# Hybrid transformer stack with decay, causal and sparse attention and expert layers

A Trainium2 kernel in raw Bass, and a series of changes to it. Each change is traced through the code, then its result is given.

The activations stay in `x_sb` as 32 tiles of 128 rows, and each layer is a series of blocks in which every engine runs its own stream. Layer norm takes statistics on the vector engine, a square root on the scalar engine and transposes on the tensor engine. Attention walks `G * B` steps: the tensor engine computes first scores for the next step's row maxima in three PSUM banks, second scores in four banks and value sums in bank 7, while the vector engine biases scores and takes maxima and the scalar engine applies Exp. Expert layers route, then run up and down products. Within a block, cross-engine order comes from `Signal` objects: a semaphore with a running base, which `sig` raises to 1 once and to which every wait adds its own count.

## The inputs

The reference program's inputs, by name, type and shape:

~~~text
L0_attn_a_x: float32 [4, 1024, 128]
L0_attn_a_w_qkv: float32 [128, 384]
L0_attn_a_w_out: float32 [128, 128]
L0_attn_a_b_out: float32 [128]
L0_attn_b_Wq: float32 [128, 128]
L0_attn_b_bq: float32 [128]
L0_attn_b_Wk: float32 [128, 128]
L0_attn_b_bk: float32 [128]
L0_attn_b_Wv: float32 [128, 128]
L0_attn_b_bv: float32 [128]
L0_attn_b_Wo: float32 [128, 128]
L0_attn_b_bo: float32 [128]
L0_attn_b_decay_params: float32 [16, 2]
L0_attn_b_mix_weights: float32 [16, 2]
L0_ffn_router_w: float32 [128, 8]
L0_ffn_w_in: float32 [8, 128, 128]
L0_ffn_b_in: float32 [8, 128]
L0_ffn_w_out: float32 [8, 128, 128]
L0_ffn_b_out: float32 [8, 128]
L1_attn_a_Wqkv: float32 [384, 128]
L1_attn_a_bqkv: float32 [384]
L1_attn_a_Wgate: float32 [128, 128]
L1_attn_a_bgate: float32 [128]
L1_attn_a_Wout: float32 [128, 128]
L1_attn_a_bout: float32 [128]
L1_attn_a_pos_bias: float32 [68, 16]
L1_attn_a_offsets: int32 [68]
L1_attn_b_qw: float32 [128, 128]
L1_attn_b_kw: float32 [128, 128]
L1_attn_b_vw: float32 [128, 128]
L1_attn_b_ow: float32 [128, 128]
L1_ffn_router_w: float32 [128, 8]
L1_ffn_w1: float32 [8, 128, 128]
L1_ffn_w2: float32 [8, 128, 128]
L1_ffn_shared_gate_up: float32 [128, 256]
L1_ffn_shared_down: float32 [128, 128]
L1_ffn_shared_gate_w: float32 [128, 1]
~~~

## The kernel

This version passes the check below. Parts that the changes do not touch are left out, as marked.

~~~python
import concourse.bass as bass
from concourse import mybir
from contextlib import ExitStack
fp32 = mybir.dt.float32
bf16 = mybir.dt.bfloat16
i32 = mybir.dt.int32
ALU = mybir.AluOpType
ACT = mybir.ActivationFunctionType
AX = mybir.AxisListType
B, T, D = 4, 1024, 128
H, HD = 16, 8
E = 8
P = 128
TILES = B * T // P
TPB = T // P
CH = 512
TPC = CH // P
NCH = B * T // CH
G, GH = 4, 4
PARTS = 3
ROWS = PARTS * PARTS * HD
VW = HD + 1
NEG = -1.0e30
SCALE = float(HD) ** -0.5
EPS = 1e-5
LN_D = 32
NOFF = 68
TABX = 1920
ROWX = TABX + 127
class Signal:
    def __init__(self, sem):
        self.sem, self.base = sem, 1
    def __call__(self, n):
        return self.sem, self.base + n
    def close(self, total):
        self.base += total
def hybrid_program(nc, t, out):
    ctx = ExitStack()
    with ctx:
        used = {}
        def sb(name, shape, dt=fp32, where=ctx):
            used[name] = used.get(name, 0) + 1
            name += f"_{used[name]}" if used[name] > 1 else ""
            return where.enter_context(nc.sbuf_tensor(name, shape, dt))
        def dram(name, shape, dt=fp32):
            return nc.dram_tensor(name, shape, dt, kind="Internal").ap()
        signals = {}
        def sig(name):
            if name not in signals:
                signals[name] = Signal(ctx.enter_context(nc.semaphore(name)))
                nc.sync.sem_inc(signals[name].sem, 1)
            return signals[name]
        x_sb = sb("x_sb", [P, TILES + TPC, D])
        stats = sb("stats", [P, TILES, 6])
        meanvar = sb("meanvar", [P, TILES + TPC, 2])
        rstd = sb("rstd", [P, TILES + TPC])
        ident = sb("ident", [P, P])
        eps = sb("eps", [P, 1])
        xn = sb("xn", [P, 2, TPC, D])
        xTc = sb("xTc", [P, 2, CH])
        V_sb = sb("V_sb", [P, B, G, TPB, GH * VW])
        bank = [ctx.enter_context(nc.psum_tensor(f"bank{i}", [P, CH], fp32)) for i in range(8)]
        q3_d = dram("q3_d", [G * B, PARTS, LN_D * T], bf16)
        k3_d = dram("k3_d", [G * B, PARTS, LN_D * T], bf16)
        ol_d = dram("ol_d", [G * B * GH, VW, T])
        rl_d = dram("rl_d", [G * B * GH, T])
        decay_d = dram("decay_d", [H, ROWX])
        bias_d = dram("bias_d", [H, T + 127])
        biasr_d = dram("biasr_d", [H, T + 127])
        decay_t = dram("decay_t", [H, P, TABX])
        bias_t = dram("bias_t", [H, P, T])
        biasr_t = dram("biasr_t", [H, P, T])
        tables_made = sig("tables_made")
        def at(ap, offset, dims):
            return bass.AP(ap.tensor, offset, dims)
        def prologue():
            W = T + 127
            with ExitStack() as mem:
# ... lines 79 to 111 left out
                LOADS = 10
# ... lines 113 to 133 left out
                def _(pool):
                    nc.gpsimd.memset(three[:], 1.0).then_inc(three_set.sem, 1)
                    nc.gpsimd.memset(V_sb[:], 1.0).then_inc(filled.sem, 1)
                    nc.gpsimd.memset(x_sb[:, TILES:TILES + TPC, :], 0.0).then_inc(filled.sem, 1)
                    nc.gpsimd.memset(meanvar[:, TILES:TILES + TPC, :], 0.0).then_inc(filled.sem, 1)
                    nc.gpsimd.memset(rstd[:, TILES:TILES + TPC], 1.0).then_inc(filled.sem, 1)
                    nc.gpsimd.memset(eps[:], EPS).then_inc(filled.sem, 1)
                @block.vector
                def _(v):
                    done = [0]
                    def step(ins):
                        done[0] += 1
                        ins.then_inc(vstep.sem, 1)
                        v.wait_ge(*vstep(done[0]))
                    v.wait_ge(*loaded(16 * LOADS))
                    step(nc.vector.tensor_scalar(clip[:], clip[:], 0.01, 0.9999, ALU.max, ALU.min))
# ... lines 150 to 165 left out
                    for r in range(2):
                        for c, (a, b) in enumerate(cuts):
                            k = r * len(cuts) + c
                            v.wait_ge(*sums(k + 1))
                            nc.vector.tensor_copy(count[:, r, a:b], bank[k][0:H, 0:b - a])
# ... lines 171 to 179 left out
                    step(nc.vector.tensor_scalar(flag[:], count[:], 0.5, NEG, ALU.is_lt, ALU.mult))
                    nc.vector.tensor_tensor(row[:], lse[:], flag[:], ALU.add).then_inc(rows_ready.sem, 1)
                @block.scalar
                def _(act):
                    act.wait_ge(*clipped(1))
                    nc.scalar.activation(lndp[:], clip[:], ACT.Ln).then_inc(logs.sem, 1)
                    nc.scalar.activation(mix_exp[:], mixes[:], ACT.Exp, bias=mix_nmax[:, 0:1]).then_inc(mixexp.sem, 1)
                    act.wait_ge(*biasmax(1))
                    nc.scalar.activation(pexp[:], pbT[:], ACT.Exp, bias=pb_nmax[:, 0:1]).then_inc(pbexp.sem, 1)
                    act.wait_ge(*logs(1))
                    for n in range(2):
                        nc.scalar.activation(power[:, n, :], dist[:], ACT.Exp, scale=lndp[:, n:n + 1]).then_inc(powers.sem, 1)
                    act.wait_ge(*esum_ready(1))
                    nc.scalar.activation(lse[:], esum[:], ACT.Ln).then_inc(lse_done.sem, 1)
                @block.tensor
                def _(pe):
                    pe.wait_ge(*loaded(16 * LOADS))
                    pe.wait_ge(*pbexp(1))
                    nc.tensor.transpose(bank[7][0:NOFF, 0:H], pexp[:], ident[0:H, 0:H]).then_inc(pexpT.sem, 1)
                    pe.wait_ge(*hot_ready(2))
                    for r in range(2):
                        for c, (a, b) in enumerate(cuts):
                            nc.tensor.matmul(bank[r * len(cuts) + c][0:96, 0:b - a], three[:], hot[:, r, a:b],
                                             start=True, stop=True).then_inc(sums.sem, 1)
        def norm_signals():
            return {n: sig("ln_" + n) for n in ("stats", "aggr", "std", "rstd", "norm", "transposed", "copied")}
        def close_norm(s):
            for n, total in (("stats", TILES // TPC), ("aggr", 1), ("std", 1), ("rstd", 1),
                             ("norm", NCH + 1), ("transposed", NCH + 1), ("copied", NCH + 1)):
                s[n].close(total)
        def vector_statistics(v, s):
            with v.Fori(0, TILES // TPC) as c:
                for k in range(TPC):
                    ins = nc.vector.bn_stats(stats[:, bass.ds(c * TPC + k, 1), :], x_sb[:, bass.ds(c * TPC + k, 1), :])
                ins.then_inc(s["stats"].sem, 1)
            v.wait_ge(*s["stats"](TILES // TPC))
            for n in range(TILES):
                ins = nc.vector.bn_aggr(meanvar[:, n, :], stats[:, n, :])
            ins.then_inc(s["aggr"].sem, 1)
            v.wait_ge(*s["std"](1))
            nc.vector.reciprocal(rstd[:, 0:TILES], rstd[:, 0:TILES]).then_inc(s["rstd"].sem, 1)
            v.wait_ge(*s["rstd"](1))
        def scalar_statistics(act, s):
            act.wait_ge(*s["aggr"](1))
            nc.scalar.activation(rstd[:, 0:TILES], meanvar[:, 0:TILES, 1], ACT.Sqrt,
                                 bias=eps[:, 0:1]).then_inc(s["std"].sem, 1)
        def vector_normalise(v, s, c, slot):
            v.wait_ge(*s["transposed"](c - 1 if not isinstance(c, int) or c > 1 else 0))
            for k in range(TPC):
                tile = c * TPC + k
                ins = nc.vector.tensor_scalar(
                    xn[:, slot, k, :], x_sb[:, tile, :] if isinstance(c, int) else x_sb[:, bass.ds(tile, 1), :],
                    meanvar[:, tile, 0:1] if isinstance(c, int) else meanvar[:, bass.ds(tile, 1), 0],
                    rstd[:, tile:tile + 1] if isinstance(c, int) else rstd[:, bass.ds(tile, 1)],
                    ALU.subtract, ALU.mult)
            ins.then_inc(s["norm"].sem, 1)
        def tensor_transpose(pe, s, c, slot):
            pe.wait_ge(*s["norm"](c + 1))
            pe.wait_ge(*s["copied"](c))
            for k in range(TPC):
                ins = nc.tensor.transpose(bank[0][:, k * P:(k + 1) * P], xn[:, slot, k, :], ident[:])
            ins.then_inc(s["transposed"].sem, 1)
        def project(cfg):
            rope, biased, gated = cfg["rope"], cfg["biased"], cfg["gated"]
            NQ = 4 if rope else 2
            with ExitStack() as mem:
                w = sb("w", [P, cfg["nw"], P], where=mem)
                b_qk = sb("b_qk", [P, 3], where=mem)
                b_q = sb("b_q", [P, 1], where=mem)
                b_v = sb("b_v", [P, P], where=mem)
                turn = sb("turn", [P, 4, T], where=mem) if rope else None
                full = sb("full", [P, 2, CH], where=mem)
                direct = sb("direct", [P, 2, CH], where=mem) if rope else None
                partner = sb("partner", [P, 2, CH], where=mem) if rope else None
# ... lines 254 to 264 left out
                def v_slot(b, half, k):
                    flat = V_sb[:, :, :, :, :].rearrange("p b g n c -> p b (g n c)")
                    tile = flat[:, bass.ds(b, 1), :].rearrange("p b (g n h d) -> p b g n h d", g=G, n=TPB, h=GH)
                    return tile[:, 0, :, half * TPC + k, :, 0:HD]
                block = mem.enter_context(nc.Block())
                nloads = 1 + 2 * biased + rope
                @block.sync
                def _(sp):
                    sp.dma_start(w[:], cfg["w"].rearrange("p (n f) -> p n f", f=P)).then_inc(loaded.sem, 16)
# ... lines 274 to 276 left out
                    if rope:
                        sp.dma_start(turn[:], t["turn"].rearrange("p (n f) -> p n f", f=T)).then_inc(loaded.sem, 16)
                    with sp.Fori(0, B) as b:
                        for half in range(2):
                            for n, dst in enumerate((q3_d, k3_d)):
# ... lines 282 to 315 left out
                def _(act):
                    scalar_statistics(act, ln)
                    def copy_transposed(c, slot):
                        act.wait_ge(*ln["transposed"](c + 1))
                        if not isinstance(c, int):
                            act.wait_ge(*(g_made if gated else v_made)(c - 1))
                        nc.scalar.activation(xTc[:, slot, :], bank[0][:], ACT.Copy).then_inc(ln["copied"].sem, 1)
                    act.wait_ge(*loaded(16 * nloads))
                    if biased:
                        act.wait_ge(*scaled(1))
                    copy_transposed(0, 0)
                    with act.Fori(0, B) as b:
                        for half in range(2):
                            c = b * 2 + half
                            copy_transposed(c + 1, 1 - half)
                            for n in range(2):
# ... lines 332 to 344 left out
                                act.wait_ge(*stored[half](b * (16 * 2 * G)))
                                nc.scalar.activation(split[:, half, n, 0, :], full[:, n, :], ACT.Copy).then_inc(hi_ready.sem, 1)
                            if not biased:
                                act.wait_ge(*v_made(c + 1))
# ... lines 349 to 357 left out
                def _(v):
# ... lines 359 to 363 left out
                    with v.Fori(0, B) as b:
                        for half in range(2):
# ... lines 366 to 382 left out
                            for n in range(2):
                                m = 2 * c + n
                                v.wait_ge(*hi_ready(m + 1))
                                nc.vector.tensor_tensor(rest[:, n, 0, :], full[:, n, :], split[:, half, n, 0, :],
                                                        ALU.subtract).then_inc(r_ready.sem, 1)
                                v.wait_ge(*r_ready(m + 1))
# ... lines 389 to 392 left out
                if rope:
                    @block.gpsimd
                    def _(pool):
                        with pool.Fori(0, B) as b:
                            for half in range(2):
                                c = b * 2 + half
                                for n in range(2):
                                    pool.wait_ge(*turned(2 * c + n + 1))
                                    pool.wait_ge(*r_ready(2 * c))
                                    nc.gpsimd.tensor_tensor(full[:, n, :], direct[:, n, :], partner[:, n, :],
                                                            ALU.add).then_inc(f_ready.sem, 1)
            close_norm(ln)
# ... lines 405 to 411 left out
        def attend(cfg):
            kind = cfg["kind"]
            full = kind == "decay"
            adds = kind == "sparse"
            STEPS = G * B
            def key_tiles(I):
                if full:
                    return list(range(TPB))
                return [0] + [j for j in range(TPC * I, TPC * (I + 1)) if j] + list(range(1, TPC * I))
            units = [(I, j, 0 if full else max(0, P * j - CH * I)) for I in range(T // CH) for j in key_tiles(I)]
            U = len(units)
            chunk_end = [u == U - 1 or units[u + 1][0] != units[u][0] for u in range(U)]
            diagonal = [] if kind != "causal" else [u for u, (I, j, q0) in enumerate(units) if j >= TPC * I]
            parts = [(h, i, m, min(CH, (T if full else P * (i + 1)) - CH * m))
                     for i in range(TPB) for h in range(GH) for m in range(T // CH) if full or P * (i + 1) > CH * m]
            NP = len(parts)
            UM = U - 2
            wide = [CH - q0 for I, j, q0 in units[:UM] for h in range(GH)]
            slot_end, n = [], 0
            for k in range(len(wide)):
                due = sum(wide[:k + 1]) * sum(p[3] for p in parts) / sum(wide)
                while n < NP and sum(p[3] for p in parts[:n + 1]) <= due + 1e-6:
                    n += 1
                slot_end.append(n)
            assert n == NP
            def slot(u, h):
                k = u * GH + h
                return range(slot_end[k - 1] if k else 0, slot_end[k]) if u < UM else range(0)
            MW = TABX if full else T
            with ExitStack() as mem:
                QA = [sb(f"QA{i}", [ROWS + 1, GH, T], bf16, where=mem) for i in range(B)]
                KA = [sb(f"KA{i}", [ROWS + 1, GH, T], bf16, where=mem) for i in range(B)]
                Vt = [sb(f"Vt{i}", [P, TPB, GH * VW], where=mem) for i in range(B)]
                Ex = sb("Ex", [P, 2, GH, CH], where=mem)
                Ov = sb("Ov", [P, T // CH, CH], where=mem)
                mx = sb("mx", [P, GH * TPB, 2], where=mem)
                nmax = sb("nmax", [P, GH * TPB], where=mem)
                nrow = sb("nrow", [GH * TPB, P], bf16, where=mem)
                waste = sb("waste", [P, 2, CH], bf16, where=mem)
                ntab = GH if kind != "causal" else 1
                tab_f = sb("tab_f", [P, 1, MW], where=mem) if kind != "causal" else None
                tab_m = sb("tab_m", [P, ntab, MW], bf16, where=mem)
                tab_e = sb("tab_e", [P, GH, MW], where=mem) if kind != "causal" else None
                pick = sb("pick", [ROWS + 1, P], bf16, where=mem) if full else None
                ready = [sig(f"at_operands{i}") for i in range(B)]
                once = sig("at_constants")
                filled = sig("at_filled")
                tabf, tabm, tabe = sig("at_row_table"), sig("at_max_table"), sig("at_exp_table")
                m_scores, m_taken = sig("at_first_scores"), sig("at_maxima")
                m_seen, d_seen = sig("at_first_scores_seen"), sig("at_diagonal_seen")
                n_ready, n_turned, n_copied, n_stored = (sig("at_negated"), sig("at_negated_turned"),
                                                         sig("at_negated_copied"), sig("at_negated_stored"))
                scores, biased, lowered, exped, masked = (sig("at_scores"), sig("at_scores_biased"),
                                                          sig("at_scores_lowered"), sig("at_exp"), sig("at_masked"))
                summed, o_out, o_stored = sig("at_values_summed"), sig("at_output_copied"), [sig("at_output_stored0"), sig("at_output_stored1")]
                block = mem.enter_context(nc.Block())
                NLOAD = 2 + PARTS
                NONCE = B + (kind == "causal") + full
                S_BANKS, M_BANKS, O_BANK = (0, 1, 2, 3), (4, 5, 6), 7
                def step_of(g, b):
                    return g * B + b
                def over_steps(eng, body):
                    with eng.Fori(0, G - 1) as g:
                        for b in range(B):
                            body(g, b, False)
                    for b in range(B):
                        body(G - 1, b, b == B - 1)
                @block.sync
                def _(sp):
                    def load(g, b):
                        it = step_of(g, b)
                        base = it * (PARTS * LN_D * T)
                        sp.dma_start(QA[b][0:ROWS, :, :], at(q3_d, base, [[0, PARTS], [GH * T, PARTS * HD], [1, GH * T]])).then_inc(ready[b].sem, 16)
                        for r in range(PARTS):
                            sp.dma_start(KA[b][r * PARTS * HD:(r + 1) * PARTS * HD, :, :],
                                         at(k3_d, base + r * (LN_D * T), [[0, PARTS], [GH * T, HD], [1, GH * T]])).then_inc(ready[b].sem, 16)
                        flat = V_sb[:, b, :, :, :].rearrange("p g n c -> p g (n c)")
                        sp.dma_start(Vt[b][:, :, :].rearrange("p n c -> p (n c)"),
                                     flat[:, g, :] if isinstance(g, int) else flat[:, bass.ds(g, 1), :]).then_inc(ready[b].sem, 16)
                    if kind == "causal":
                        sp.dma_start(tab_m[:, 0, :], t["causal"]).then_inc(once.sem, 16)
                    for i in range(B):
                        sp.dma_start(KA[i][ROWS:ROWS + 1, :, :], t["ones"]).then_inc(once.sem, 16)
                    if full:
                        sp.dma_start(pick[:], t["pick"]).then_inc(once.sem, 16)
                    def load_tab_m(g):
                        for h in range(GH):
                            n = g * GH + h
                            sp.wait_ge(*tabm(n))
                            sp.dma_start(tab_f[:, 0, :], at(decay_t if full else biasr_t, n * (P * MW),
                                                            [[MW, P], [1, MW]])).then_inc(tabf.sem, 16)
                    def load_tab_e(g):
                        for h in range(GH):
                            if not isinstance(g, int) or g > 0:
                                sp.wait_ge(*biased(g * (B * U * GH)))
                            sp.dma_start(tab_e[:, h, :], at(decay_t if full else bias_t, (g * GH + h) * (P * MW),
                                                            [[MW, P], [1, MW]])).then_inc(tabe.sem, 16)
                    def store_row(b, it):
                        sp.wait_ge(*n_copied(it + 1))
                        sp.dma_start(QA[b][ROWS:ROWS + 1, :, :], nrow[:]).then_inc(n_stored.sem, 16)
# ... lines 512 to 519 left out
                    store_row(0, 0)
                    def body(g, b, last):
                        it = step_of(g, b)
                        more = not (isinstance(g, int) and g == G - 1)
                        def stores(I):
                            sp.wait_ge(*o_out(it * 2 + I + 1))
                            for h in range(GH):
                                sp.dma_start(at(ol_d, it * (GH * VW * T) + (h * VW * T + I * CH), [[T, VW], [1, CH]]),
                                             Ov[32 * h:32 * h + VW, I, :]).then_inc(o_stored[I].sem, 16)
# ... lines 529 to 542 left out
                def _(pe):
                    def first_scores(g, b, some):
                        it = step_of(g, b)
                        for n in some:
                            h, i, m, width = parts[n]
                            pe.wait_ge(*m_taken(it * NP + max(0, n - 2)))
                            nc.tensor.matmul(bank[M_BANKS[n % 3]][:, 0:width], QA[b][0:ROWS, h, i * P:(i + 1) * P],
                                             KA[b][0:ROWS, h, m * CH:m * CH + width], start=True,
                                             stop=True).then_inc(m_scores.sem, 1)
                    def turn_maxima(it):
                        pe.wait_ge(*n_ready(it + 1))
                        nc.tensor.transpose(bank[M_BANKS[0]][0:GH * TPB, 0:P], nmax[:], ident[:]).then_inc(n_turned.sem, 1)
                    def values(g, b, u):
                        it = step_of(g, b)
                        I, j, q0 = units[u]
                        pe.wait_ge(*exped((it * U + u + 1) * GH))
                        if u in diagonal:
                            pe.wait_ge(*masked(it * len(diagonal) + diagonal.index(u) + 1))
                        first = u == 0 or chunk_end[u - 1]
                        if first:
                            pe.wait_ge(*o_out(it * 2 + I))
                        for h in range(GH):
                            ins = nc.tensor.matmul(bank[O_BANK][32 * h:32 * h + VW, q0:CH],
                                                   Vt[b][:, j, h * VW:(h + 1) * VW], Ex[:, u % 2, h, 0:CH - q0],
                                                   start=first, stop=chunk_end[u])
                        ins.then_inc(summed.sem, 1)
                    def second_scores(g, b, u, h):
                        it = step_of(g, b)
                        I, j, q0 = units[u]
                        n = (it * U + u) * GH + h
                        pe.wait_ge(*exped(n - GH + 1 if b > 0 or u > 0 else n - h))
                        nc.tensor.matmul(bank[S_BANKS[h]][:, 0:CH - q0],
                                         KA[b][0:ROWS + (not full), h, j * P:(j + 1) * P],
                                         QA[b][0:ROWS + (not full), h, I * CH + q0:(I + 1) * CH],
                                         start=True, stop=True).then_inc(scores.sem, 1)
                    def lower_scores(g, b, u, h):
                        it = step_of(g, b)
                        I, j, q0 = units[u]
                        pe.wait_ge(*biased((it * U + u) * GH + h + 1))
                        nc.tensor.matmul(bank[S_BANKS[h]][:, :], pick[:], QA[b][0:ROWS + 1, h, I * CH:(I + 1) * CH],
                                         start=False, stop=True, skip_group_check=True).then_inc(lowered.sem, 1)
                    pe.wait_ge(*once(16 * NONCE))
                    pe.wait_ge(*ready[0](16 * NLOAD))
                    first_scores(0, 0, range(NP))
                    turn_maxima(0)
                    def body(g, b, last):
                        it = step_of(g, b)
                        nb = (b + 1) % B
                        ng = g + 1 if nb == 0 else g
                        pe.wait_ge(*n_stored(16 * (it + 1)))
                        pe.wait_ge(*filled(1))
                        if not last:
                            pe.wait_ge(*ready[nb]((ng + 1) * (16 * NLOAD)))
                        for u in range(U):
                            for h in range(GH):
                                second_scores(g, b, u, h)
                                if not last:
                                    first_scores(ng, nb, slot(u, h))
                                if full and h > 0:
                                    lower_scores(g, b, u, h - 1)
                            if full:
                                lower_scores(g, b, u, GH - 1)
                            if u > 0:
                                values(g, b, u - 1)
                            if not last and u == UM:
                                turn_maxima(it + 1)
                        values(g, b, U - 1)
                    over_steps(pe, body)
                @block.scalar
                def _(act):
                    def copy_row(it):
                        act.wait_ge(*n_turned(it + 1))
                        if not (isinstance(it, int) and it == 0):
                            act.wait_ge(*n_stored(16 * it))
                        nc.scalar.activation(nrow[:], bank[M_BANKS[0]][0:GH * TPB, 0:P], ACT.Copy).then_inc(n_copied.sem, 1)
                    copy_row(0)
                    def copy_output(it, I):
                        act.wait_ge(*summed(it * U + max(n for n, x in enumerate(units) if x[0] == I) + 1))
                        if not (isinstance(it, int) and it == 0):
                            act.wait_ge(*o_stored[I](it * (16 * GH)))
                        nc.scalar.activation(Ov[:, I, :], bank[O_BANK][:], ACT.Copy).then_inc(o_out.sem, 1)
                    def body(g, b, last):
                        it = step_of(g, b)
                        for u in range(U):
                            I, j, q0 = units[u]
                            for h in range(GH):
                                n = (it * U + u) * GH + h
                                act.wait_ge(*(scores if kind == "causal" else lowered if full else biased)(n + 1))
                                if h == 0 and b + u > 0:
                                    act.wait_ge(*summed(it * U + u - 1))
                                elif h == 0:
                                    act.wait_ge(*summed(it * U))
                                nc.scalar.activation(Ex[:, u % 2, h, 0:CH - q0], bank[S_BANKS[h]][:, 0:CH - q0],
                                                     ACT.Exp).then_inc(exped.sem, 1)
                            if u > 0 and chunk_end[u - 1]:
                                copy_output(it, 0)
                            if not last and u == UM:
                                copy_row(it + 1)
                        copy_output(it, 1)
                    over_steps(act, body)
                @block.vector
                def _(v):
# ... lines 645 to 649 left out
                    def convert_tables(g):
                        for h in range(GH):
                            n = g * GH + h
                            v.wait_ge(*tabf(16 * (n + 1)))
                            nc.vector.tensor_copy(tab_m[:, h, :], tab_f[:, 0, :]).then_inc(tabm.sem, 1)
                        v.wait_ge(*tabm(g * GH + GH))
                    def maxima(it, some):
                        for n in some:
                            h, i, m, width = parts[n]
                            if not (isinstance(it, int) and it == 0 and n < 2):
                                v.wait_ge(*m_taken(it * NP + n - 1))
                            v.wait_ge(*m_scores(it * NP + n + 1))
                            v.sem_inc(m_seen.sem, 1)
                            c0 = CH * m + (TPB - 1 - i) * P
                            tab = tab_m[:, h if kind != "causal" else 0, c0:c0 + width]
# ... lines 665 to 668 left out
                    def negate(it):
                        v.wait_ge(*m_taken((it + 1) * NP))
                        if not (isinstance(it, int) and it == 0):
                            v.wait_ge(*n_turned(it))
                        nc.vector.tensor_reduce(nmax[:], mx[:], AX.X, ALU.max, negate=True).then_inc(n_ready.sem, 1)
# ... lines 674 to 676 left out
                    negate(0)
                    def body(g, b, last):
                        it = step_of(g, b)
                        nb = (b + 1) % B
# ... lines 681 to 685 left out
                        for u in range(U):
                            I, j, q0 = units[u]
                            c0 = CH * I + q0 - P * j + (TABX - T if full else 0)
                            for h in range(GH):
                                if kind != "causal":
                                    v.wait_ge(*scores((it * U + u) * GH + h + 1))
                                    s = bank[S_BANKS[h]][:, 0:CH - q0]
                                    nc.vector.tensor_tensor(s, s, tab_e[:, h, c0:c0 + CH - q0],
                                                            ALU.mult if full else ALU.add).then_inc(biased.sem, 1)
                                if not last:
                                    maxima(it + 1, slot(u, h))
# ... lines 697 to 699 left out
                if diagonal:
                    @block.gpsimd
                    def _(pool):
                        def body(g, b, last):
                            it = step_of(g, b)
                            for k, u in enumerate(diagonal):
                                pool.wait_ge(*exped((it * U + u + 1) * GH))
                                pool.sem_inc(d_seen.sem, 1)
                                tile = Ex[:, u % 2, :, 0:P]
                                nc.gpsimd.affine_select(out=tile, in_=tile, compare_op=ALU.is_ge, fill=0.0, base=0,
                                                        pattern=[[0, GH], [1, P]], channel_multiplier=-1).then_inc(masked.sem, 1)
                        over_steps(pool, body)
# ... lines 712 to 722 left out
        def finish_attention(cfg):
            gated, biased = cfg["gated"], cfg["out_biased"]
            with ExitStack() as mem:
# ... lines 726 to 729 left out
                O = sb("O", [P, 2, T], where=mem)
                R = sb("R", [P, 2, T], where=mem)
                N = sb("N", [P, 2, T], where=mem)
# ... lines 733 to 738 left out
                NL = 1 + biased
# ... lines 740 to 781 left out
                    def _(pool):
                        pool.wait_ge(*loaded(16 * NL))
                        for c in range(NCH):
                            dst = x_sb[:, c * TPC:(c + 1) * TPC, :]
                            nc.gpsimd.tensor_tensor(dst, dst, b_o[:, :].unsqueeze(1).to_broadcast([P, TPC, D]),
                                                    ALU.add).then_inc(bias_added.sem, 1)
# ... lines 788 to 805 left out
        def route(cfg, mem_xT, weight):
            shared = cfg["shared"]
            NR = E + shared
            with ExitStack() as mem:
# ... lines 810 to 824 left out
                def _(sp):
                    sp.dma_start(w_r[:], cfg["w_r"]).then_inc(loaded.sem, 16)
                    sp.dma_start(number[:], t["number"].partition_broadcast(P)).then_inc(loaded.sem, 16)
# ... lines 828 to 842 left out
                def _(act):
                    scalar_statistics(act, ln)
                    def copy_transposed(c, slot):
                        act.wait_ge(*ln["transposed"](c + 1))
                        if not isinstance(c, int):
                            act.wait_ge(*made(c - 1))
                            act.wait_ge(*xT_kept(c - 1))
                        nc.scalar.activation(xTc[:, slot, :], bank[0][:], ACT.Copy).then_inc(ln["copied"].sem, 1)
                    copy_transposed(0, 0)
                    with act.Fori(0, NCH // 2) as cc:
                        for half in range(2):
                            c = cc * 2 + half
                            copy_transposed(c + 1, 1 - half)
                            act.wait_ge(*ln["copied"](c + 1))
                            nc.scalar.activation(mem_xT[:, bass.ds(c * CH, CH)], xTc[:, half, :], ACT.Copy).then_inc(xT_kept.sem, 1)
                    act.wait_ge(*shift_ready(1))
                    nc.scalar.activation(shifted[:], shifted[:], ACT.Exp).then_inc(exp_ready.sem, 1)
                    if shared:
                        nc.scalar.activation(total[:, 1, :], logits[:, :, E], ACT.Exp, scale=-1.0).then_inc(exp_ready.sem, 1)
                @block.vector
                def _(v):
# ... lines 864 to 875 left out
                    def chained(ins):
                        done[0] += 1
                        ins.then_inc(step.sem, 1)
                        v.wait_ge(*step(done[0]))
                    wide = [P, TILES, E]
                    countdown = number[:, :].unsqueeze(1).to_broadcast(wide)
# ... lines 882 to 912 left out
        def experts(cfg, xT, weight):
            shared = cfg["shared"]
            NR = E + shared
            NE = E + shared
            act_fn = ACT.Silu if shared else ACT.Gelu_apprx_tanh
            with ExitStack() as mem:
# ... lines 919 to 931 left out
                NL = 2 if shared else 3 + TPC
                ADDS = NE * TPC + (not shared)
                H_BANKS, GATE_BANK, UP_BANK, Y_BANKS, B_BANK = (0, 1), 2, 3, (4, 5), 6
                @block.sync
                def _(sp):
                    sp.dma_start(w_up[:], cfg["w_up"].rearrange("p (e f) -> p e f", f=P)).then_inc(loaded.sem, 16)
                    sp.dma_start(w_down[:], cfg["w_down"].rearrange("p (e f) -> p e f", f=P)).then_inc(loaded.sem, 16)
                    if not shared:
                        sp.dma_start(b_up[:], cfg["b_up"]).then_inc(loaded.sem, 16)
                        sp.wait_ge(*filled(1))
                        for k in range(TPC):
                            sp.dma_start(b_down[k * E:(k + 1) * E, k * P:(k + 1) * P], cfg["b_down"]).then_inc(loaded.sem, 16)
                if not shared:
                    @block.gpsimd
                    def _(pool):
                        nc.gpsimd.memset(b_down[:], 0.0).then_inc(filled.sem, 1)
                        nc.gpsimd.memset(wst[:], 0.0).then_inc(filled.sem, 1)
                        pool.wait_ge(*filled(2))
                        with pool.Fori(0, NCH // 2) as cc:
                            for half in range(2):
                                c = cc * 2 + half
                                pool.wait_ge(*turned(cc * 2))
                                nc.gpsimd.tensor_copy(wst[:, half, 0:TPC * E].rearrange("p (n e) -> p n e", e=E),
                                                      weight[:, bass.ds(c * TPC, TPC), 0:E]).then_inc(staged.sem, 1)
                @block.tensor
                def _(pe):
                    pe.wait_ge(*loaded(16 * NL))
                    def down_products(c, half, e):
                        d = half * NE + e
                        pe.wait_ge(*(active(c * E + e + 1) if e < E else gated(c + 1)))
                        pe.wait_ge(*added_before(c, half, e))
                        for k in range(TPC):
                            ins = nc.tensor.matmul(bank[Y_BANKS[d % 2]][:, k * P:(k + 1) * P],
                                                   h[:, d % 2, k * P:(k + 1) * P], w_down[:, e, :], start=True, stop=True)
                        ins.then_inc(down.sem, 1)
                    def added_before(c, half, e):
                        if e >= 2:
                            return added(c * ADDS + (e - 1) * TPC)
                        return added(c * ADDS if half == 0 else c * ADDS - (not shared) - (1 - e) * TPC)
# ... lines 971 to 1050 left out
        def epilogue():
            with ExitStack() as mem:
                stored = sig("x_stored")
                block = mem.enter_context(nc.Block())
                @block.sync
                def _(sp):
                    sp.dma_start(out.rearrange("(n p) f -> p n f", p=P), x_sb[:, 0:TILES, :]).then_inc(stored.sem, 16)
                    sp.wait_ge(*stored(16))
        gate_sb = [None]
        def attention(cfg):
            with ExitStack() as mem:
                if cfg["gated"]:
                    gate_sb[0] = sb("gate_sb", [P, B * T], where=mem)
                project(cfg)
                attend(cfg)
                finish_attention(cfg)
        def moe(cfg):
            with ExitStack() as mem:
                xT = sb("xT", [P, B * T], where=mem)
                weight = sb("weight", [P, TILES, E + 1], where=mem)
                route(cfg, xT, weight)
                experts(cfg, xT, weight)
# ... lines 1073 to 1089 left out
def kernel(**inputs):
# ... lines 1091 to 1093 left out
    def get(name):
        return np.asarray(inputs[name])
    perm = np.array([(GH * g + h) * HD + d for g in range(G) for d in range(HD) for h in range(GH)])
    swap = np.array([(GH * g + h) * HD + (d ^ 1) for g in range(G) for d in range(HD) for h in range(GH)])
    def side_by_side(*parts):
        return np.ascontiguousarray(np.concatenate(parts, axis=1))
    def column(*rows):
        return np.ascontiguousarray(np.stack(rows, axis=1))
    def experts(w):
        return np.ascontiguousarray(w.transpose(1, 0, 2).reshape(P, -1))
# ... lines 1104 to 1152 left out
    for name, value in a.items():
        value = np.ascontiguousarray(value)
        arrays[f"in_{name}"] = value
        tensors[name] = nc.dram_tensor(f"in_{name}", value.shape, mybir.dt.from_np(value.dtype), kind="ExternalInput").ap()
    out = nc.dram_tensor("out_x", (B * T, D), fp32, kind="ExternalOutput").ap()
# ... lines 1158 to 1161 left out
~~~

## The check

Each version is built for the chip and then run in the instruction-level simulator with its race detector on. The run must end, and the outputs must be finite and agree with the reference within bounds. A version can fail by a data race (a PSUM bank conflict among them), a semaphore race, a deadlock, NaN or inf, wrong values, a read of memory that it has not written, or a refusal by the build. The simulator fills memory that was never written with NaN and refuses most reads of bytes that still belong to an earlier tile.

## Change 1, to the kernel above

~~~diff
--- before.py
+++ after.py
@@ -29,7 +29,7 @@
 ROWX = TABX + 127
 class Signal:
     def __init__(self, sem):
-        self.sem, self.base = sem, 1
+        self.sem, self.base = sem, 0
     def __call__(self, n):
         return self.sem, self.base + n
     def close(self, total):
~~~

The change starts `Signal.base` at 0 instead of 1, while `sig` still issues `nc.sync.sem_inc(signals[name].sem, 1)` for each new semaphore. Two things are to be checked: whether `v.wait_ge(*vstep(done[0]))` passes only after the instruction that `step` has just issued completes, and whether `loaded(16 * LOADS)` is reached only after all sixteen increments of every load.

`sig` still raises every new semaphore to 1 from the sync engine, and `base` is now 0. The first `step` sets `done[0]` to 1, so `vstep(1)` asks for a count of 1, which that increment alone supplies. The wait can therefore pass while the instruction just issued is still running.

`LOADS = 10`, so `loaded(16 * LOADS)` asks for 160. The count starts at 1, so 159 of the 160 load increments are enough. The Trainium skill (DMA: Bandwidth & Descriptors) says that only the full 16 means a transfer has landed, so one share of a load can be missing.

The scalar engine is freed sooner. Its stream opens with `act.wait_ge(*clipped(1))`, again a threshold of 1, met before the vector engine has clipped anything. The next line, `nc.scalar.activation(lndp[:], clip[:], ACT.Ln)`, reads `clip`, whose contents come through the loads that the vector engine awaits before touching it. This read awaits no load at all, whereas the vector engine's needs 159 increments, so `clip` is read here first, unwritten.

Verdict: it reads memory that it has not written, or goes out of bounds.

Result: the version read memory that it had not written, or went out of bounds.

~~~text
RuntimeError: Attempt to read data for sbuf tensor clip (id: 16) accessed memory that's uninitialized
~~~

## Change 2, to the kernel above

~~~diff
--- before.py
+++ after.py
@@ -204,7 +204,7 @@
         def norm_signals():
             return {n: sig("ln_" + n) for n in ("stats", "aggr", "std", "rstd", "norm", "transposed", "copied")}
         def close_norm(s):
-            for n, total in (("stats", TILES // TPC), ("aggr", 1), ("std", 1), ("rstd", 1),
+            for n, total in (("stats", TILES // TPC), ("aggr", TILES // TPC), ("std", 1), ("rstd", 1),
                              ("norm", NCH + 1), ("transposed", NCH + 1), ("copied", NCH + 1)):
                 s[n].close(total)
         def vector_statistics(v, s):
@@ -213,14 +213,15 @@
                     ins = nc.vector.bn_stats(stats[:, bass.ds(c * TPC + k, 1), :], x_sb[:, bass.ds(c * TPC + k, 1), :])
                 ins.then_inc(s["stats"].sem, 1)
             v.wait_ge(*s["stats"](TILES // TPC))
-            for n in range(TILES):
-                ins = nc.vector.bn_aggr(meanvar[:, n, :], stats[:, n, :])
-            ins.then_inc(s["aggr"].sem, 1)
+            with v.Fori(0, TILES // TPC) as c:
+                for k in range(TPC):
+                    ins = nc.vector.bn_aggr(meanvar[:, bass.ds(c * TPC + k, 1), :], stats[:, bass.ds(c * TPC + k, 1), :])
+                ins.then_inc(s["aggr"].sem, 1)
             v.wait_ge(*s["std"](1))
             nc.vector.reciprocal(rstd[:, 0:TILES], rstd[:, 0:TILES]).then_inc(s["rstd"].sem, 1)
             v.wait_ge(*s["rstd"](1))
         def scalar_statistics(act, s):
-            act.wait_ge(*s["aggr"](1))
+            act.wait_ge(*s["aggr"](TILES // TPC))
             nc.scalar.activation(rstd[:, 0:TILES], meanvar[:, 0:TILES, 1], ACT.Sqrt,
                                  bias=eps[:, 0:1]).then_inc(s["std"].sem, 1)
         def vector_normalise(v, s, c, slot):
~~~

The change moves the `bn_aggr` instructions into a `Fori` loop that increments `aggr` once per `TPC` tiles, and adjusts its wait and its `close_norm` total. Two things are to be checked: whether the increments per `vector_statistics` call equal both the count `scalar_statistics` awaits and the total `close_norm` adds, and whether the `bass.ds` slices give `bn_aggr` each tile's own `stats` and `meanvar` entries.

`TILES` is 4 * 1024 / 128 = 32 and `TPC` is 4, so the new `Fori` makes 8 trips. Each trip increments `aggr` once, on its fourth `bn_aggr`, which gives 8 increments per call. `scalar_statistics` waits for `s["aggr"](TILES // TPC)`, which is 8, and `close_norm` adds 8 to the base. The next layer norm therefore starts its thresholds exactly where the count stands. The eighth increment rides on tile 31, the last of the 32 instructions in a queue that the Trainium skill (PSUM — Partial Sum Buffer) calls strict FIFO, so Sqrt reads `meanvar[:, 0:TILES, 1]` behind all of them.

The index `c * TPC + k` runs over 0 to 31, each value once. `stats` has 32 entries, and the `bn_stats` loop fills them with the same `bass.ds` expression; `v.wait_ge(*s["stats"](TILES // TPC))` collects that loop's 8 increments before the first `bn_aggr`. `meanvar` has 36 entries, so indices up to 31 stay inside it and leave the four padding entries alone. Each tile's mean and variance land in its own slot.

Verdict: it passes the check.

Result: the version passed the check.

## Change 3, to the kernel above

~~~diff
--- before.py
+++ after.py
@@ -437,6 +437,9 @@
             def slot(u, h):
                 k = u * GH + h
                 return range(slot_end[k - 1] if k else 0, slot_end[k]) if u < UM else range(0)
+            def ahead(k):
+                done = slot_end[min(k, len(slot_end) - 1)] if k >= 0 else 0
+                return min(slot_end[min(k + 1, len(slot_end) - 1)], done + 3)
             MW = TABX if full else T
             with ExitStack() as mem:
                 QA = [sb(f"QA{i}", [ROWS + 1, GH, T], bf16, where=mem) for i in range(B)]
@@ -593,19 +596,24 @@
                         pe.wait_ge(*filled(1))
                         if not last:
                             pe.wait_ge(*ready[nb]((ng + 1) * (16 * NLOAD)))
-                        for u in range(U):
-                            for h in range(GH):
-                                second_scores(g, b, u, h)
-                                if not last:
-                                    first_scores(ng, nb, slot(u, h))
-                                if full and h > 0:
-                                    lower_scores(g, b, u, h - 1)
-                            if full:
-                                lower_scores(g, b, u, GH - 1)
-                            if u > 0:
-                                values(g, b, u - 1)
-                            if not last and u == UM:
-                                turn_maxima(it + 1)
+                        slots = [(u, h) for u in range(U) for h in range(GH)]
+                        LAG = 2
+                        if not last:
+                            first_scores(ng, nb, range(ahead(-1)))
+                        for k, (u, h) in enumerate(slots):
+                            second_scores(g, b, u, h)
+                            if not last:
+                                first_scores(ng, nb, range(ahead(k - 1), ahead(k)))
+                            if full and k >= LAG:
+                                lower_scores(g, b, *slots[k - LAG])
+                            if h == GH - 1:
+                                if u > 0:
+                                    values(g, b, u - 1)
+                                if not last and u == UM:
+                                    turn_maxima(it + 1)
+                        if full:
+                            for k in range(len(slots) - LAG, len(slots)):
+                                lower_scores(g, b, *slots[k])
                         values(g, b, U - 1)
                     over_steps(pe, body)
                 @block.scalar
~~~

The change issues `first_scores` ahead of its slot through a new `ahead`, and issues `lower_scores` two slots after its `second_scores`. Two things are to be checked: whether each early `first_scores` waits only on `m_taken` counts the vector engine can reach from scores already issued, and whether each delayed `lower_scores` is issued before any `second_scores` or `values` whose `exped` wait depends on it.

After slot `k` the vector engine has run `maxima` through part `slot_end[k] - 1`, having waited for no `scores` beyond slot `k`. Part `n` waits for `n - 2` maxima of its step. `ahead(k)` is at most `slot_end[k] + 3`, so after `second_scores` of slot `k` the largest `n - 2` is `slot_end[k]`. Those maxima need parts up to `n - 3` and scores up to slot `k`, all issued earlier. Before slot 0 only parts 0 to 2 can go out; they need the maxima of the step before theirs, and the turned maxima that share `M_BANKS[0]` with part 0 are already copied, because `body` first waits for `n_stored(16 * (it + 1))`. `ahead` ends at `NP`, so every part is issued.

`second_scores` of slot `k` waits for the Exp of slot `k - 4`, whose `lower_scores` went out at slot `k - 2`. `values(g, b, u - 1)` stands at slot `4u + 3` and needs Exp through slot `4u - 1`, lowered at slot `4u + 1`. The last two lowerings precede `values(g, b, U - 1)`.

Between a score and its lowering, the next two slots use other `S_BANKS`. The Trainium skill (PSUM — Partial Sum Buffer) confines a `first_mm` clear to one bank, so `start=False` still accumulates.

Verdict: it passes the check.

Result: the version passed the check.
